# A change to a kernel

A Trainium2 kernel in Tile for eight cores. Each change is traced through the code before it is run; then its result is given, and at the end why.

## The inputs

From the reference program:

~~~python
kernel_name = 'mk_adaln_d2_jaxref_r8_0a9a56'
~~~

The reference program's inputs, by name, type and shape, before any split over the cores:

~~~text
L0_attn_x: bfloat16 [4, 512, 128]
L0_attn_Wqkv: bfloat16 [384, 128]
L0_attn_Wout: bfloat16 [128, 128]
L0_attn_bout: bfloat16 [128]
L0_ffn_rms_w: bfloat16 [128]
L0_ffn_gate_w: bfloat16 [8, 128]
L0_ffn_W1: bfloat16 [8, 128, 512]
L0_ffn_b1: bfloat16 [8, 512]
L0_ffn_W2: bfloat16 [8, 512, 128]
L0_ffn_b2: bfloat16 [8, 128]
L0_c: bfloat16 [4, 128]
L0_wmod: bfloat16 [128, 768]
L1_attn_past_states: bfloat16 [2, 1, 256, 128]
L1_attn_Wq: bfloat16 [128, 128]
L1_attn_bq: bfloat16 [128]
L1_attn_Wk: bfloat16 [128, 128]
L1_attn_bk: bfloat16 [128]
L1_attn_Wv: bfloat16 [128, 128]
L1_attn_bv: bfloat16 [128]
L1_attn_Wo: bfloat16 [128, 128]
L1_attn_bo: bfloat16 [128]
L1_attn_Wrq: bfloat16 [128, 128]
L1_attn_brq: bfloat16 [128]
L1_attn_Wrk: bfloat16 [128, 128]
L1_attn_brk: bfloat16 [128]
L1_attn_Wrv: bfloat16 [128, 128]
L1_attn_brv: bfloat16 [128]
L1_attn_Wg: bfloat16 [256, 128]
L1_attn_bg: bfloat16 [128]
L1_ffn_Wg: bfloat16 [128, 8]
L1_ffn_W1: bfloat16 [8, 128, 512]
L1_ffn_W3: bfloat16 [8, 128, 512]
L1_ffn_W2: bfloat16 [8, 512, 128]
L1_c: bfloat16 [4, 128]
L1_wmod: bfloat16 [128, 768]
~~~

## The kernel

This version passes the check below.

~~~python
import contextlib
import numpy as np
import concourse.bass as bass
import concourse.tile as tile
from concourse import mybir
from concourse.libnrt import (
    PhysicalAddress,
    get_dma_mask_from_physical,
    logical_to_physical_core_id,
)
F32 = mybir.dt.float32
BF = mybir.dt.bfloat16
FH = mybir.dt.float16
ALU = mybir.AluOpType
ACTF = mybir.ActivationFunctionType
AX = mybir.AxisListType
SCALE = 8.0 ** -0.5
NEG = -1.0e30
def input_shard_spec():
    b = ("core_a", "core_b")
    return {
        "L0_attn_x": (b, None, None),
        "L0_c": (b, None),
        "L1_c": (b, None),
    }
def _tables():
    cols = {}
    parts = []
    off = 0
    def add(name, a):
        nonlocal off
        a = np.asarray(a, np.float32)
        cols[name] = (off, a.shape[1])
        parts.append(a)
        off += a.shape[1]
    p = np.arange(128)
    r = p % 32
    add("ident", np.eye(128))
    add("sgq", -1.0 * ((r >= 8) & (r < 16))[:, None])
    sk = -1.0 * ((r >= 16) & (r < 24))
    add("sgk", (sk + (r == 24) + (r == 25))[:, None])
    add("hm", np.stack([p // 32 == j for j in range(4)], 1))
    add("aug", np.stack([r == 24, r == 25], 1))
    add("e0", np.broadcast_to(p[:, None] == 0, (128, 128)))
    add("iota8", np.broadcast_to(np.arange(8), (128, 8)))
    mk = np.zeros((2, 128, 64), np.float32)
    mq = np.zeros((2, 128, 256), np.float32)
    for c in range(2):
        a = np.arange(64)
        mk[c] = np.where(p[:, None] <= 2 * a[None] + c, 0.0, NEG)
        mq[c] = np.where(np.arange(256)[None] <= 2 * p[:, None] + c, 0.0, NEG)
    common = np.concatenate(parts, 1)
    return common, cols, np.concatenate([mk, mq], 2)
class Ordered:
    def __init__(self, tc, eng):
        self.tc, self.eng, self.after = tc, eng, None
    def __getattr__(self, name):
        f = getattr(self.eng, name)
        def call(*a, **k):
            r = f(*a, **k)
            if self.after is not None and hasattr(r, "ins"):
                info = mybir.DependencyInfo(mybir.DependencyClass.NoSync, mybir.DependencyReason.DATA)
                self.tc.add_manual_dep(r.ins, self.after.ins.name, info, reason="issue order")
            return r
        return call
def kernel(tc, ins, outs):
    nc = tc.nc
    out = outs[0]
    G = nc.gpsimd
    V, S, T = Ordered(tc, nc.vector), Ordered(tc, nc.scalar), Ordered(tc, nc.tensor)
    common, cols, percore = _tables()
    groups = [list(range(8))]
    NCOM = common.shape[1]
    com_d = nc.inline_tensor(common, name="com_tab")
    per_d = nc.inline_tensor(percore, name="per_tab")
    pid = nc.partition_id()
    par = pid % 2
    st = contextlib.ExitStack()
    with st:
        wp = st.enter_context(tc.sbuf_pool(name="w", bufs=1))
        sp = st.enter_context(tc.sbuf_pool(name="s", bufs=2))
        pmx = st.enter_context(tc.psum_pool(name="pmx", bufs=3))
        pex = st.enter_context(tc.psum_pool(name="pex", bufs=2))
        po = st.enter_context(tc.psum_pool(name="po", bufs=1))
        pm = st.enter_context(tc.psum_pool(name="pm", bufs=2))
        def bmx():
            return pmx.tile([128, 512], F32, name="mx")
        def bex():
            return pex.tile([128, 512], F32, name="ex")
        def misc(dt=F32):
            return pm.tile([128, 512 if dt == F32 else 1024], dt, name="misc")
        x0 = ins["L0_attn_x"]
        SY = nc.sync
        def load(name, shape, ap, eng=None, dt=BF):
            t = wp.tile(shape, dt, name=name)
            (eng or SY).dma_start(out=t[:], in_=ap)
            return t
        def col(name, v, eng=None):
            return load(name, [128, 1], v.rearrange("(d o) -> d o", o=1), eng)
        xf = load("xf", [128, 4, 128], x0[0].rearrange("(t p) d -> p t d", p=128))
        com = load("com", [128, NCOM], com_d[:, :], S, F32)
        c0 = load("c0", [128, 1], ins["L0_c"].rearrange("o k -> k o"))
        wqkv = load("wqkv", [128, 3, 128], ins["L0_attn_Wqkv"].rearrange("(s e) d -> e s d", s=3), S)
        wmod0 = load("wmod0", [128, 768], ins["L0_wmod"][:, :])
        per = load("per", [128, 320], per_d[bass.ds(par, 1)].rearrange("o p f -> (o p) f"), G, F32)
        xo = load("xo", [128, 2, 128], x0[0].rearrange("(b a c) d -> a c b d", c=2, b=2)[:, bass.ds(par, 1)].rearrange("a c b d -> a (c b) d"), G)
        wout = load("wout", [128, 128], ins["L0_attn_Wout"][:, :])
        gatew = load("gatew", [8, 128], ins["L0_ffn_gate_w"][:, :])
        bout_bc = load("bout_bc", [128, 128], ins["L0_attn_bout"].rearrange("(o d) -> o d", o=1).to_broadcast([128, 128]))
        rmsw = col("rmsw", ins["L0_ffn_rms_w"])
        past = load("past", [128, 4, 128], ins["L1_attn_past_states"].rearrange("q b (t p) d -> p (q b t) d", p=128))
        wl = {}
        c1 = load("c1", [128, 1], ins["L1_c"].rearrange("o k -> k o"))
        wmod1 = load("wmod1", [128, 768], ins["L1_wmod"][:, :])
        for n in ("Wrk", "Wrv", "Wq", "Wk", "Wv", "Wo", "Wrq"):
            wl[n] = load("l1" + n, [128, 128], ins["L1_attn_" + n][:, :])
        wg2 = load("wg2", [128, 2, 128], ins["L1_attn_Wg"].rearrange("(s d) e -> d s e", s=2))
        bl = {}
        for n in ("bv", "bo", "brv", "bg"):
            bl[n] = col("l1" + n, ins["L1_attn_" + n])
        wgate1 = load("wgate1", [128, 8], ins["L1_ffn_Wg"][:, :])
        b1p = wp.tile([128, 512], BF, name="b1p")
        b2p = wp.tile([128, 1024], BF, name="b2p")
        biasq = wp.tile([128, 2, 512], BF, name="biasq")
        mpl_s, mpl_r, mpad = [], [], []
        for blk in range(2):
            a = wp.tile([128, 4, 4, 32], FH, name=f"mpls{blk}")
            V.memset(a[:], 0.0)
            mpl_s.append(a)
            a = wp.tile([128, 4, 4, 32], FH, name=f"mplr{blk}")
            V.memset(a[:], 0.0)
            mpl_r.append(a)
            a = wp.tile([128, 128], FH, name=f"mpad{blk}")
            V.memset(a[:], 0.0)
            mpad.append(a)
        pts = [wp.tile([128, 512], FH, name=f"pt{i}") for i in range(8)]
        pt_n = [0]
        def next_pt(kind):
            pt_n[0] += 1
            return pts[pt_n[0] % 4 + 4 * kind] if kind < 2 else pts[pt_n[0] % 8]
        va0 = wp.tile([128, 4, 16, 17], FH, name="va0")
        var = wp.tile([128, 4, 16, 17], FH, name="var")
        va1 = wp.tile([128, 4, 16, 17], FH, name="va1")
        for a in (va0, var, va1):
            V.memset(a[:, :, :, 16:17], 1.0)
        V.memset(b1p[:], 0.0)
        mh = wp.tile([128, 8], F32, name="mh")
        G.memset(mh[:], -0.5)
        kz0 = wp.tile([128, 16, 512], FH, name="kz0")
        kzr = wp.tile([128, 16, 512], FH, name="kzr")
        for i in range(4):
            G.memset(kz0[:, 4 * i:4 * i + 4].rearrange("p a b -> p (a b)").bitcast(F32), 0.0)
        zero = wp.tile([128, 1], F32, name="zero")
        V.memset(zero[:], 0.0)
        for i, t in enumerate(pts):
            if i < 4:
                V.memset(t[:].rearrange("p (a k) -> p a k", a=2)[:, :, 0:64], 0.0)
            else:
                V.memset(t[:, 0:64], 0.0)
        w1 = load("w1", [128, 8, 512], ins["L0_ffn_W1"].rearrange("e d f -> d e f"))
        w2 = load("w2", [128, 8, 4, 128], ins["L0_ffn_W2"].rearrange("e (f c) d -> f e c d", c=4))
        SY.dma_start(out=b1p[0:8, :], in_=ins["L0_ffn_b1"][:, :])
        f1 = load("f1", [128, 8, 512], ins["L1_ffn_W1"].rearrange("e d f -> d e f"))
        def tab(name):
            o, n = cols[name]
            return com[:, o:o + n]
        hT1 = wp.tile([128, 2, 2, 128], FH, name="hT1")
        hTp = wp.tile([128, 2, 2, 128], FH, name="hTp")
        every = wp.tile([128, 2, 8, 128], BF, name="every")
        S.activation(every[:].rearrange("p k r d -> p (k r d)").bitcast(F32), com[:, 0:1].to_broadcast([128, 1024]), ACTF.Copy, scale=0.0)
        cc = st.enter_context(tc.collective(replica_groups=groups, shared_outs=[hTp[:], every[:]], sems=4))
        sem_x = cc.sems[0:2]
        sem_g = cc.sems[2:4]
        idf = tab("ident")
        idb = wp.tile([128, 128], BF, name="idb")
        V.tensor_copy(idb[:], idf)
        sgq, sgk, aug, iota8, hm = tab("sgq"), tab("sgk"), tab("aug"), tab("iota8"), tab("hm")
        acopy = lambda o, i: S.activation(o, i, ACTF.Copy)
        idh = wp.tile([128, 128], FH, name="idh")
        acopy(idh[:], idf)
        hmb = wp.tile([128, 4, 128], FH, name="hmb")
        acopy(hmb[:], hm.unsqueeze(2).to_broadcast([128, 4, 128]))
        mkb = wp.tile([128, 64], BF, name="mkb")
        mqb = wp.tile([128, 256], BF, name="mqb")
        e0 = wp.tile([128, 128], BF, name="e0")
        mark = {}
        def rstd(ms_ap, n, eps, nm):
            r = sp.tile([128, n], F32, name=f"r{n}{nm}")
            v = sp.tile([128, n], F32, name=f"v{n}{nm}")
            mark["eps"] = V.tensor_scalar(v[:], ms_ap, eps, None, ALU.add)
            G.tensor_tensor(r[:], v[:], mh[:, 0:n], ALU.pow)
            return r
        def stats(aps, nm):
            n = len(aps)
            bs = sp.tile([128, n, 6], F32, name=f"bs{n}{nm}")
            mv = sp.tile([128, n, 2], F32, name=f"mv{n}{nm}")
            for i, a in enumerate(aps):
                V.bn_stats(bs[:, i], a)
                V.bn_aggr(mv[:, i], bs[:, i])
            return mv
        def lnorm(dst_list, aps, nm):
            mv = stats(aps, nm)
            r = rstd(mv[:, :, 1], len(aps), 1e-5, nm)
            if nm == "a":
                G.tensor_scalar(one[:], r[:, 0:1], 0.0, 1.0, ALU.mult, ALU.add)
            for i, a in enumerate(aps):
                mark["z"] = V.tensor_scalar(dst_list[i], a, mv[:, i, 0:1], r[:, i:i + 1], ALU.subtract, ALU.mult)
        one = wp.tile([128, 1], F32, name="one")
        zf = wp.tile([128, 4, 128], F32, name="zf")
        lnorm([zf[:, i] for i in range(4)], [xf[:, i] for i in range(4)], "a")
        gcopy = lambda o, i: G.tensor_scalar(o, i, one[:], None, ALU.mult)
        gcopy(mqb[:], per[:, 64:320])
        gcopy(mkb[:], per[:, 0:64])
        gzero = lambda o: gcopy(o, zero[:].to_broadcast([128, o.shape[1]]))
        gzero(b2p[:].bitcast(F32))
        gzero(biasq[:].rearrange("p a b -> p (a b)").bitcast(F32))
        SY.dma_start(out=b2p[0:1, :], in_=ins["L0_ffn_b2"].rearrange("(o e) d -> o (e d)", o=1))
        for i, n in enumerate(("bq", "brq")):
            for r in range(3):
                SY.dma_start(out=biasq[0:1, i].rearrange("p (h z) -> p h z", z=32)[:, :, 8 * r:8 * r + 8],
                             in_=ins["L1_attn_" + n].rearrange("(o h e) -> o h e", o=1, e=8))
        def mods(ct, wm, nm):
            sg = sp.tile([128, 1], F32, name="sg")
            S.activation(sg[:], ct[:], ACTF.Tanh, scale=0.5)
            sc = sp.tile([128, 1], F32, name="sc")
            hc = sp.tile([128, 1], F32, name="hc")
            V.tensor_scalar(hc[:], ct[:], 0.5, None, ALU.mult)
            V.scalar_tensor_tensor(sc[:], sg[:], 1.0, hc[:], ALU.add, ALU.mult)
            s3 = wp.tile([128, 3], BF, name="s3" + nm)
            rs = sp.tile([128, 1], F32, name="rs_")
            V.tensor_copy(s3[:, 0:1], sc[:])
            V.tensor_tensor(rs[:], sc[:], s3[:, 0:1], ALU.subtract)
            V.tensor_copy(s3[:, 1:2], rs[:])
            V.tensor_tensor(s3[:, 2:3], rs[:], s3[:, 1:2], ALU.subtract)
            ps = misc()
            for s in range(6):
                for k in range(3):
                    T.matmul(ps[:, s:s + 1], wm[:, s * 128:(s + 1) * 128], s3[:, k:k + 1], start=(k == 0), stop=(k == 2))
            mt = wp.tile([128, 6], F32, name="mt" + nm)
            V.tensor_copy(mt[:], ps[:, 0:6])
            V.tensor_scalar(mt[:, 1:2], mt[:, 1:2], 1.0, None, ALU.add)
            if nm == "1":
                V.tensor_scalar(mt[:, 4:5], mt[:, 4:5], 1.0, None, ALU.add)
            s0 = 2 if nm == "0" else 5
            n = 768 - 128 * s0
            mr = wp.tile([128, 6 - s0, 128], F32, name="mr" + nm)
            ps = misc()
            for k in range(3):
                T.matmul(ps[:, 0:n], s3[:, k:k + 1].to_broadcast([128, 128]), wm[:, 128 * s0:768], start=(k == 0), stop=(k == 2))
            S.activation(mr[:].rearrange("p s d -> p (s d)"), ps[:, 0:n], ACTF.Copy)
            def clampg(g, n, neg=-0.25):
                a = sp.tile([128, n], F32, name=f"cga{n}")
                b = sp.tile([128, n], F32, name=f"cgb{n}")
                V.tensor_scalar(b[:], g, neg, None, ALU.min)
                V.scalar_tensor_tensor(a[:], g, 0.25, b[:], ALU.max, ALU.subtract)
                V.scalar_tensor_tensor(a[:], g, 0.0, a[:], ALU.is_ge, ALU.mult)
                V.tensor_tensor(g, a[:], b[:], ALU.add)
            if nm == "1":
                clampg(mt[:, 2:3], 1)
                clampg(mr[:, 0], 128)
                return mt, mr
            def finish():
                pos = wp.tile([128, 1], F32, name="pos")
                V.tensor_scalar(pos[:], hf[:, 256:257], 0.0, 1.0, ALU.mult, ALU.add)
                neg = wp.tile([128, 1], F32, name="neg")
                V.tensor_scalar(neg[:], pos[:], -0.25, None, ALU.mult)
                V.tensor_scalar(mr[:, 2], mr[:, 2], pos[:], None, ALU.add)
                clampg(mr[:, 0], 128, neg[:])
                clampg(mr[:, 3], 128, neg[:])
            return mt, mr, finish
        mt0, mr0, mods0_end = mods(c0, wmod0, "0")
        def replicate(name, src, eng):
            t = wp.tile([128, 4, 4, 32], BF, name=name)
            G.memset(t[:, :, :, 24:32], 0.0)
            for r in range(3):
                eng(t[:, :, :, 8 * r:8 * r + 8], src.rearrange("p (g j e) -> p g j e", g=4, j=4))
            return t
        def trps(src, n=128):
            ps = misc(BF)
            T.transpose(ps[:, 0:n], src, idb[0:n, 0:n])
            return ps[:, 0:n]
        wq0 = replicate("wq0", trps(wqkv[:, 0]), acopy)
        wk0 = replicate("wk0", trps(wqkv[:, 1]), acopy)
        wv0 = wp.tile([128, 128], BF, name="wv0")
        acopy(wv0[:], trps(wqkv[:, 2]))
        woutT = wp.tile([128, 128], F32, name="woutT")
        acopy(woutT[:], trps(wout[:]))
        gwT = wp.tile([128, 8], F32, name="gwT")
        acopy(gwT[:], trps(gatew[:], 8))
        gcopy(e0[:], tab("e0"))
        e2 = wp.tile([128, 128], BF, name="e2")
        G.tensor_scalar(e2[:], tab("e0"), one[:], 2.0, ALU.mult, ALU.mult)
        wrk1 = replicate("wrk1", wl["Wrk"][:], gcopy)
        wk1 = replicate("wk1", wl["Wk"][:], gcopy)
        wq1 = replicate("wq1", wl["Wq"][:], gcopy)
        wrq1 = replicate("wrq1", wl["Wrq"][:], gcopy)
        wo1 = wp.tile([128, 128], F32, name="wo1")
        gcopy(wo1[:], wl["Wo"][:])
        wgt = wp.tile([128, 8], F32, name="wgt")
        gcopy(wgt[:], wgate1[:])
        for i in range(8):
            gzero(kzr[:, 2 * i:2 * i + 2].rearrange("p a b -> p (a b)").bitcast(F32))
        def ksplit(dst, ps, np_):
            t = sp.tile([128, 512], FH, name="kst")
            n = 512 // np_
            for p in range(np_):
                S.activation(t[:, n * p:n * p + n], ps[:, n * p:n * p + n], ACTF.Identity, bias=aug[:, p:p + 1])
            V.scalar_tensor_tensor(dst, t[:], sgk[:, 0:1], ps, ALU.mult, ALU.add)
        def vsplit(va, kb, n, ps):
            v = ps.rearrange("p (k h e) -> p k h e", k=n, h=16)
            for k in range(n):
                S.activation(va[:, kb + k, :, 0:8], v[:, k], ACTF.Copy)
                V.tensor_tensor(va[:, kb + k, :, 8:16], v[:, k], va[:, kb + k, :, 0:8], ALU.subtract)
        def qsplit(ps):
            t = sp.tile([128, 512], FH, name="qst")
            q = sp.tile([128, 4, 128], FH, name="qs")
            for i in range(2):
                c_ = slice(256 * i, 256 * i + 256)
                S.activation(t[:, c_], ps[:, c_], ACTF.Copy)
                V.scalar_tensor_tensor(q[:, 2 * i:2 * i + 2].rearrange("p g q -> p (g q)"), t[:, c_], sgq[:, 0:1], ps[:, c_], ALU.mult, ALU.add)
            return q
        def qmask(q):
            m = sp.tile([128, 4, 4, 128], FH, name="qm")
            for g in range(2):
                V.tensor_tensor(m[:, g], q[:, g].unsqueeze(1).to_broadcast([128, 4, 128]), hmb[:], ALU.mult)
            for j in range(4):
                S.activation(m[:, 2:4, j], q[:, 2:4], ACTF.Copy, scale=hm[:, j:j + 1])
            return m[:].rearrange("p g j q -> p (g j) q")
        def attn_half(st_, ks, blk):
            qs, qm = st_["q"], st_["qm"]
            mpl = mpl_s[blk]
            cq = sp.tile([128, 4, 128], FH, name="cq")
            st_["cq"] = cq
            mh2 = sp.tile([128, 2, 4, 4], F32, name="mh2")
            for hf_ in range(2):
                for un in range(8):
                    b = bmx()
                    g, j = un // 2, 2 * un % 4
                    for i in range(2):
                        T.matmul(b[:, 256 * i:256 * i + 256], qm[:, 2 * un + i], ks[:, g, 256 * hf_:256 * hf_ + 256], start=True, stop=True)
                    V.tensor_reduce(mh2[:, hf_, g, j:j + 2], b[:].rearrange("p (a t) -> p a t", a=2), AX.X, ALU.max, negate=True)
                    if hf_ and un % 4 == 3:
                        V.tensor_tensor(mpl[:, g - 1:g + 1, :, 24], mh2[:, 0, g - 1:g + 1], mh2[:, 1, g - 1:g + 1], ALU.min)
                        max_rows(mpl, g, cq, qs)
                    yield
        def max_rows(mpl, g, cq, qs):
            mps = misc()
            for i, k in enumerate((g - 1, g)):
                T.matmul(mps[:, i * 128:(i + 1) * 128], mpl[:, k].rearrange("p j z -> p (j z)"), idh[:], start=True, stop=True)
            V.tensor_tensor(cq[:, g - 1:g + 1], mps[:, 0:256].rearrange("p (g q) -> p g q", q=128), qs[:, g - 1:g + 1], ALU.add)
        def attn_max(st_, qa, ka, P, causal, blk):
            qs = st_["q"]
            mpl = (mpl_s if P == 1 else mpl_r)[blk]
            cq = sp.tile([128, 4, 128], FH, name="cq")
            st_["cq"] = cq
            small = causal and blk == 0
            for un in range(8 if small else 16):
                b = bmx()
                if small:
                    for i in range(2):
                        h = 2 * un + i
                        T.matmul(b[:, 256 * i:256 * i + 256], idb[:], mqb[:], start=True, stop=False)
                        T.matmul(b[:, 256 * i:256 * i + 256], qa(h), ka(h)[:, 0:256], start=False, stop=True)
                    h0, n = 2 * un, 2
                else:
                    h0, n = un, 1
                    if causal:
                        T.matmul(b[:, 256:512], idb[:], mqb[:], start=True, stop=False)
                        T.matmul(b[:, 256:512], qa(h0), ka(h0)[:, 256:512], start=False, stop=True)
                        T.matmul(b[:, 0:256], qa(h0), ka(h0)[:, 0:256], start=True, stop=True)
                    else:
                        T.matmul(b[:], qa(h0), ka(h0), start=True, stop=True)
                g, j = h0 // 4, h0 % 4
                if P == 2:
                    V.tensor_reduce(mpl[:, g, j, 24:26], b[:].rearrange("p (q t) -> p q t", q=2), AX.X, ALU.max, negate=True)
                else:
                    V.tensor_reduce(mpl[:, g, j:j + n, 24], b[:].rearrange("p (a t) -> p a t", a=n), AX.X, ALU.max, negate=True)
                if (h0 + n) % 8 == 0:
                    max_rows(mpl, g, cq, qs)
                yield
        def attn_exp(key, st_, kz, va, P, causal, blk):
            cq = st_["cq"]
            t1 = sp.tile([128, 2, 2, 16, 8], F32, name="t1")[:, 0:P]
            small = causal and blk == 0
            kind = (0 if small else 1) if causal else 2
            for p in range(P):
                ot = po.tile([128, 512], F32, name="o")
                o = ot[:, 0:272].rearrange("p (h e) -> p h e", h=16)
                oc = lambda h, kb: h if P == 1 else 8 * (kb // 2) + h % 8
                pend = []
                for un in range(8 if small or P == 2 else 16):
                    if small:
                        pcs = [(256 * i + 128 * s, 2 * un + i, 1 - s, 64 * (1 - s)) for i in range(2) for s in range(2)]
                    elif causal:
                        pcs = [(128 * s, un, 3 - s, 64 * (s == 0)) for s in range(4)]
                    elif P == 2:
                        pcs = [(256 * i + 128 * s, 8 * p + 2 * (un // 2) + i, 2 * (un % 2) + s, 0) for i in range(2) for s in range(2)]
                    else:
                        pcs = [(128 * s, un, s, 0) for s in range(4)]
                    b = bex()
                    for c_, h, kb, q0 in pcs:
                        diag = causal and kb >= (0 if small else 2)
                        T.matmul(b[:, c_ + q0:c_ + 128], kz[:, h, kb * 128:(kb + 1) * 128], cq[:, h // 4, q0:128], start=True, stop=not diag)
                        if diag:
                            T.matmul(b[:, c_ + q0:c_ + q0 + 64], idb[:], mkb[:], start=False, stop=True)
                    pt = next_pt(kind)
                    if small:
                        v = lambda t: t[:].rearrange("p (a k) -> p a k", a=2)[:, :, 64:256]
                    elif causal:
                        v = lambda t: t[:, 64:512]
                    else:
                        v = lambda t: t[:]
                    S.activation(v(pt), v(b), ACTF.Exp, scale=SCALE)
                    def pv(pcs=pcs, pt=pt):
                        hs_ = [x[1] for x in pcs]
                        for k, (c_, h, kb, q0) in enumerate(pcs):
                            T.matmul(o[:, oc(h, kb)], pt[:, c_:c_ + 128], va[:, kb, h], start=(k == 0 or hs_[k - 1] != h),
                                     stop=(k == len(pcs) - 1 or hs_[k + 1] != h))
                    pend.append(pv)
                    if len(pend) > 2:
                        pend.pop(0)()
                    yield
                for f_ in pend:
                    f_()
                rc = sp.tile([128, 16], F32, name="rc")
                V.reciprocal(rc[:], o[:, :, 16])
                if P == 1:
                    V.tensor_tensor(t1[:, p].rearrange("p l h e -> p h l e"), o[:, :, 0:16].rearrange("p h (l e) -> p h l e", l=2),
                                    rc[:].unsqueeze(2).unsqueeze(3).to_broadcast([128, 16, 2, 8]), ALU.mult)
                else:
                    for i in range(2):
                        V.tensor_tensor(t1[:, i, :, 8 * p:8 * p + 8].rearrange("p l h e -> p h l e"),
                                        o[:, 8 * i:8 * i + 8, 0:16].rearrange("p h (l e) -> p h l e", l=2),
                                        rc[:, 8 * i:8 * i + 8].unsqueeze(2).unsqueeze(3).to_broadcast([128, 8, 2, 8]), ALU.mult)
                yield
            ps = misc()
            n = 2 * P
            tv = t1.rearrange("p a l h e -> p (a l) (h e)")
            for k in range(n):
                T.matmul(ps[:, 0:128], tv[:, k], idf, start=(k == 0), stop=(k == n - 1))
            st_["c"] = ps[:, 0:128]
            yield
        tp = misc()
        for i in range(4):
            T.transpose(tp[:, i * 128:(i + 1) * 128], zf[:, i], idf)
        hf = wp.tile([128, 512], F32, name="hf")
        hTs = wp.tile([128, 2, 512], FH, name="hTs")
        for c_ in (slice(0, 256), slice(256, 512)):
            S.activation(hTs[:, 0, c_], tp[:, c_], ACTF.Identity, scale=mt0[:, 1:2], bias=mt0[:, 0:1])
            V.tensor_scalar(hf[:, c_], tp[:, c_], mt0[:, 1:2], mt0[:, 0:1], ALU.mult, ALU.add)
            V.tensor_tensor(hTs[:, 1, c_], hf[:, c_], hTs[:, 0, c_], ALU.subtract)
        hq = wp.tile([128, 2, 2, 128], FH, name="hq")
        for l in range(2):
            V.tensor_copy(hq[:, l], hTs[:, l].rearrange("p (b a c) -> p c b a", c=2, b=2)[:, bass.ds(par, 1)].rearrange("p c b a -> p (c b) a"))
        def spread(kz, ks, g0, ng, c0_, n):
            kv = kz[:].rearrange("p (g j) k -> p j g k", j=4)
            for j in range(4):
                r_ = slice(32 * j, 32 * j + 32)
                SY.dma_start(out=kv[r_, j, g0:g0 + ng, c0_:c0_ + n], in_=ks[r_, g0:g0 + ng, c0_:c0_ + n])
        def keys(ks, kz, w, parts, aug_half, bank):
            for g in range(4):
                b = bank()
                for k, a in enumerate(parts):
                    T.matmul(b[:], w[:, g].rearrange("p j z -> p (j z)"), a, start=(k == 0), stop=(k == len(parts) - 1))
                ksplit(ks[:, g], b[:], 2 if aug_half else 1)
                if g % 2:
                    spread(kz, ks, g - 1, 2, 0, 512)
                yield
        def values(va, kb, w, parts):
            ps = misc()
            for i, pl in enumerate(parts):
                for k, a in enumerate(pl):
                    T.matmul(ps[:, i * 128:(i + 1) * 128], a, w, start=(k == 0), stop=(k == len(pl) - 1))
            vsplit(va, kb, len(parts), ps[:, 0:128 * len(parts)])
        ks0 = wp.tile([128, 4, 512], FH, name="ks0")
        kz1 = kz0
        xb = wp.tile([128, 2, 128], F32, name="xb")
        gab = wp.tile([128, 128], F32, name="gab")
        rmsf = wp.tile([128, 1], F32, name="rmsf")
        def l0_consts():
            mods0_end()
            V.tensor_tensor(woutT[:], woutT[:], mr0[:, 0], ALU.mult)
            V.tensor_tensor(gab[:], mr0[:, 0], bout_bc[:], ALU.mult)
            for blk in range(2):
                V.tensor_tensor(xb[:, blk], xo[:, blk], gab[:], ALU.add)
            V.tensor_copy(rmsf[:], rmsw[:])
        ksr = wp.tile([128, 4, 512], FH, name="ksr")
        prep = {}
        def prep_gen():
            prep["m1"] = mods(c1, wmod1, "1")
            yield
            tp = misc(BF)
            for i in range(4):
                T.transpose(tp[:, i * 128:(i + 1) * 128], past[:, i], idb[:])
            pT = wp.tile([128, 512], BF, name="pT")
            acopy(pT[:], tp[:, 0:512])
            yield
            yield from keys(ksr, kzr, wrk1, [pT[:]], True, bmx)
            bf = wp.tile([128, 4], F32, name="bf")
            for i, n in enumerate(("bv", "bo", "brv", "bg")):
                V.tensor_copy(bf[:, i:i + 1], bl[n][:])
            bop = wp.tile([128, 1], F32, name="bop")
            ps = misc()
            T.matmul(ps[:, 0:1], wl["Wo"][:], bl["bv"][:], start=True, stop=True)
            V.tensor_tensor(bop[:], ps[:, 0:1], bf[:, 1:2], ALU.add)
            bgh = wp.tile([128, 1], F32, name="bgh")
            V.tensor_scalar(bgh[:], bf[:, 3:4], 0.5, None, ALU.mult)
            prep["bop"], prep["bgh"], prep["brv"] = bop, bgh, bf[:, 2:3]
            yield
            values(var, 0, wl["Wrv"][:], [[pT[:, kb * 128:(kb + 1) * 128]] for kb in range(4)])
            yield
        x1 = wp.tile([128, 2, 128], F32, name="x1")
        x2 = wp.tile([128, 2, 128], F32, name="x2")
        x3 = wp.tile([128, 2, 128], F32, name="x3")
        def bc_mask(m8, pool):
            r = []
            for i in range(2):
                bv = pool()[:].rearrange("p (e q) -> p e q", e=4)
                for e in range(4):
                    T.matmul(bv[:, e], m8[:, 4 * i + e:4 * i + e + 1].to_broadcast([128, 128]), idh[:], start=True, stop=True)
                r.append(bv)
            return r
        def top8(lps):
            lg = lps
            v8 = sp.tile([128, 8], F32, name="v8")
            i8 = sp.tile([128, 8], mybir.dt.uint32, name="i8")
            V.max(v8[:], lg)
            V.max_index(i8[:], v8[:], lg)
            i8f = sp.tile([128, 8], F32, name="i8f")
            V.tensor_copy(i8f[:], i8[:])
            return lg, v8, i8f
        def exchange(blk):
            for arm in tc.SwitchCoreId([mybir.EngineType.Pool], n=512):
                lg = arm.logical
                peer = lg - lg % 8 + ((lg % 8) ^ 1)
                pd = logical_to_physical_core_id(peer, arm.node_id_4, trn_type="TRN2")
                ps_ = logical_to_physical_core_id(lg, arm.node_id_4, trn_type="TRN2")
                pa = PhysicalAddress.from_phys(pd)
                mask = get_dma_mask_from_physical(ps_, pd)
                cc.remote_dma(hTp[:, blk], hT1[:, blk], remote_sem=sem_x[blk], pid=pa.pnc, routing_id=pa.rid, dma_engine_mask=mask)
        def l0_query(st_, blk):
            ps = misc()
            for g in range(4):
                for l in range(2):
                    T.matmul(ps[:, g * 128:(g + 1) * 128], wq0[:, g].rearrange("p j z -> p (j z)"), hq[:, l, blk], start=(l == 0), stop=(l == 1))
            st_["q"] = qsplit(ps[:])
            st_["qm"] = qmask(st_["q"])
        def l0_tail(st_, blk):
            ct = sp.tile([128, 128], F32, name="ct")
            acopy(ct[:], st_["c"])
            yield
            ps = misc()
            T.matmul(ps[:, 0:128], ct[:], woutT[:], start=True, stop=True)
            yield
            V.tensor_tensor(x1[:, blk], ps[:, 0:128], xb[:, blk], ALU.add)
            z = sp.tile([128, 128], F32, name="z")
            mv = stats([x1[:, blk]], "b")
            r = rstd(mv[:, :, 1], 1, 1e-5, "b")
            V.scalar_tensor_tensor(z[:], x1[:, blk], mv[:, 0, 0:1], mr0[:, 2], ALU.subtract, ALU.mult)
            yield
            V.scalar_tensor_tensor(z[:], z[:], r[:], mr0[:, 1], ALU.mult, ALU.add)
            ms = sp.tile([128, 1], F32, name="ms")
            zq = sp.tile([128, 128], F32, name="zq")
            S.activation(zq[:], z[:], ACTF.Square, scale=128.0 ** -0.5, accum_out=ms[:])
            r = rstd(ms[:], 1, 1e-6, "c")
            yield
            zh = sp.tile([128, 128], F32, name="zh")
            mark["zh"] = V.tensor_scalar(zh[:], z[:], r[:], None, ALU.mult)
            yield
            tp = misc()
            T.transpose(tp[:, 0:128], zh[:], idf)
            xn = sp.tile([128, 128], F32, name="xn")
            S.activation(xn[:], tp[:, 0:128], ACTF.Copy, scale=rmsf[:])
            xs = sp.tile([128, 2, 128], FH, name="xs")
            V.tensor_scalar(xs[:, 0], tp[:, 0:128], rmsf[:], None, ALU.mult)
            yield
            V.tensor_tensor(xs[:, 1], xn[:], xs[:, 0], ALU.subtract)
            yield
            ps = misc()
            T.matmul(ps[:, 0:8], xn[:], gwT[:], start=True, stop=True)
            lg, v8, i8f = top8(ps[:, 0:8])
            yield
            nm = sp.tile([128, 1], F32, name="nm")
            V.tensor_scalar(nm[:], v8[:, 0:1], -1.0, None, ALU.mult)
            ex = sp.tile([128, 8], F32, name="ex")
            se = sp.tile([128, 1], F32, name="se")
            S.activation(ex[:], lg, ACTF.Exp, bias=nm[:], accum_out=se[:])
            rs = sp.tile([128, 1], F32, name="rs")
            V.reciprocal(rs[:], se[:])
            mp = mpad[blk]
            V.tensor_scalar(mp[:, 0:8], iota8, i8f[:, 0:1], None, ALU.is_equal)
            mw = sp.tile([128, 8], F32, name="mw")
            V.tensor_scalar(mw[:], mp[:, 0:8], rs[:], 0.5, ALU.mult, ALU.mult)
            yield
            mb = bc_mask(mp[:, 0:8], bmx)
            ps = misc()
            T.matmul(ps[:, 0:128], mp[:], idh[:], start=True, stop=True)
            mbs = sp.tile([128, 8, 128], FH, name="mbs")
            xm = sp.tile([128, 2, 8, 128], FH, name="xm")
            for i in range(2):
                h_ = slice(4 * i, 4 * i + 4)
                acopy(mbs[:, h_], mb[i])
                for l in range(2):
                    V.tensor_tensor(xm[:, l, h_], mbs[:, h_], xs[:, l].unsqueeze(1).to_broadcast([128, 4, 128]), ALU.mult)
                yield
            mT = sp.tile([128, 128], FH, name="mT")
            acopy(mT[:], ps[:, 0:128])
            hp = misc()
            hs = sp.tile([128, 2, 4, 128], FH, name="hs")
            hsv = hs[:].rearrange("p l c q -> p l (c q)")
            th = sp.tile([128, 512], F32, name="th")
            hsf = sp.tile([128, 512], F32, name="hsf")
            def w1_part(fc):
                for e in range(8):
                    for l in range(2):
                        T.matmul(hp[:, fc * 128:(fc + 1) * 128], w1[:, e].rearrange("p (f c) -> p c f", c=4)[:, fc], xm[:, l, e], start=(e == 0 and l == 0), stop=False)
                    if e == 3:
                        yield
                T.matmul(hp[:, fc * 128:(fc + 1) * 128], b1p[:].rearrange("p (f c) -> p c f", c=4)[:, fc], mT[:], start=False, stop=True)
                yield
            def silu_half(k):
                c_ = slice(256 * k, 256 * k + 256)
                S.activation(th[:, c_], hp[:, c_], ACTF.Tanh, scale=0.5)
                V.scalar_tensor_tensor(hsf[:, c_], th[:, c_], 1.0, hp[:, c_], ALU.add, ALU.mult)
                acopy(hsv[:, 0, c_], hsf[:, c_])
                V.tensor_tensor(hsv[:, 1, c_], hsf[:, c_], hsv[:, 0, c_], ALU.subtract)
            yield from w1_part(0)
            yield from w1_part(1)
            silu_half(0)
            yield from w1_part(2)
            yield from w1_part(3)
            silu_half(1)
            yield
            b = [bex(), bex()]
            for k in range(2):
                for g in range(2):
                    if k == 0:
                        T.matmul(b[g][:], e2[:], b2p[:, 512 * g:512 * g + 512], start=True, stop=False)
                    for l in range(2):
                        for fc in (2 * k, 2 * k + 1):
                            st_["w2"] = T.matmul(b[g][:].rearrange("p (e d) -> p e d", e=4), hs[:, l, fc], w2[:, 4 * g:4 * g + 4, fc], start=False, stop=(k == 1 and l == 1 and fc == 3))
                        yield
            bv = lambda e: b[e // 4][:, (e % 4) * 128:(e % 4 + 1) * 128]
            acc = [sp.tile([128, 128], F32, name=f"acc{i}") for i in range(2)]
            for e in range(4):
                if e < 2:
                    V.tensor_scalar(acc[e][:], bv(e), mw[:, e:e + 1], None, ALU.mult)
                else:
                    V.scalar_tensor_tensor(acc[e % 2][:], bv(e), mw[:, e:e + 1], acc[e % 2][:], ALU.mult, ALU.add)
            yield
            for e in range(4, 8):
                V.scalar_tensor_tensor(acc[e % 2][:], bv(e), mw[:, e:e + 1], acc[e % 2][:], ALU.mult, ALU.add)
            st_["acc"] = V.tensor_tensor(acc[1][:], acc[0][:], acc[1][:], ALU.add)
            t = sp.tile([128, 128], F32, name="t0")
            V.tensor_tensor(t[:], acc[1][:], mr0[:, 3], ALU.mult)
            st_["x2"] = V.tensor_tensor(x2[:, blk], t[:], x1[:, blk], ALU.add)
            yield
            z1 = sp.tile([128, 128], F32, name="z")
            lnorm([z1[:]], [x2[:, blk]], "d")
            st_["eps"], st_["z"] = mark["eps"], mark["z"]
            yield
            tp = misc()
            T.transpose(tp[:, 0:128], z1[:], idf)
            yield
            h1 = sp.tile([128, 128], F32, name="h1")
            mt1 = prep["m1"][0]
            S.activation(hT1[:, blk, 0], tp[:, 0:128], ACTF.Identity, scale=mt1[:, 1:2], bias=mt1[:, 0:1])
            V.tensor_scalar(h1[:], tp[:, 0:128], mt1[:, 1:2], mt1[:, 0:1], ALU.mult, ALU.add)
            st_["hT"] = V.tensor_tensor(hT1[:, blk, 1], h1[:], hT1[:, blk, 0], ALU.subtract)
            exchange(blk)
            yield
        def adv(g, n=1000):
            for _ in range(n):
                try:
                    next(g)
                except StopIteration:
                    return
        def until(g, st_, key):
            while key not in st_:
                adv(g, 1)
        def merge(*jobs):
            tot = max(n for _, n in jobs)
            done = [0] * len(jobs)
            for t in range(1, tot + 1):
                for i, (g, n) in enumerate(jobs):
                    while done[i] * tot < n * t:
                        adv(g, 1)
                        done[i] += 1
        A = [{}, {}]
        f3, f2 = w1, w2
        ks1 = ks0
        def key_part(part, src):
            c_ = slice(128 * part, 128 * part + 128)
            b = bmx()
            for g in range(4):
                for l in range(2):
                    T.matmul(b[:, g * 128:(g + 1) * 128], wk1[:, g].rearrange("p j z -> p (j z)"), src[:, l], start=(l == 0), stop=(l == 1))
            t = sp.tile([128, 512], FH, name="kst")
            S.activation(t[:], b[:], ACTF.Identity, bias=aug[:, 0:1])
            V.scalar_tensor_tensor(ks1[:, :, c_], t[:].rearrange("p (g k) -> p g k", g=4), sgk[:, 0:1], b[:].rearrange("p (g k) -> p g k", g=4), ALU.mult, ALU.add)
            yield
        def val_part(part, src):
            values(va1, part, wl["Wv"][:], [[src[:, l] for l in range(2)]])
        def qproj(w, parts, bi):
            ps = misc()
            for g in range(4):
                for k, a in enumerate(parts):
                    T.matmul(ps[:, g * 128:(g + 1) * 128], w[:, g].rearrange("p j z -> p (j z)"), a, start=(k == 0), stop=False)
                T.matmul(ps[:, g * 128:(g + 1) * 128], biasq[:, bi, g * 128:(g + 1) * 128], e0[:], start=False, stop=True)
            return qsplit(ps[:])
        def l1_mid(st_, blk):
            bop = prep["bop"]
            ct = sp.tile([128, 128], F32, name="ct")
            acopy(ct[:], st_["c"])
            yield
            ps = misc()
            T.matmul(ps[:, 0:128], wo1[:], ct[:], start=True, stop=True)
            yield
            oT = sp.tile([128, 128], F32, name="oT")
            os_ = sp.tile([128, 2, 128], FH, name="os")
            S.activation(os_[:, 0], ps[:, 0:128], ACTF.Identity, bias=bop[:])
            V.tensor_scalar(oT[:], ps[:, 0:128], bop[:], None, ALU.add)
            V.tensor_tensor(os_[:, 1], oT[:], os_[:, 0], ALU.subtract)
            st_["q"] = qproj(wrq1, [os_[:, 0], os_[:, 1]], 1)
            st_["oT"], st_["os"] = oT, os_
            yield
        def l1_mix(st_, blk):
            oT, os_ = st_["oT"], st_["os"]
            mt1, bgh, brv = prep["m1"][0], prep["bgh"], prep["brv"]
            rT = sp.tile([128, 128], F32, name="rT")
            rTh = sp.tile([128, 128], FH, name="rTh")
            S.activation(rTh[:], st_["c"], ACTF.Identity, scale=0.5, bias=brv)
            V.tensor_scalar(rT[:], st_["c"], 0.5, brv, ALU.mult, ALU.add)
            yield
            ps = misc()
            for l in range(2):
                T.matmul(ps[:, 0:128], wg2[:, 0], os_[:, l], start=(l == 0), stop=False)
            T.matmul(ps[:, 0:128], wg2[:, 1], rTh[:], start=False, stop=True)
            tg = sp.tile([128, 128], F32, name="tg")
            S.activation(tg[:], ps[:, 0:128], ACTF.Tanh, scale=0.5, bias=bgh[:])
            df = sp.tile([128, 128], F32, name="df")
            V.tensor_tensor(df[:], rT[:], oT[:], ALU.subtract)
            V.tensor_scalar(df[:], df[:], mt1[:, 2:3], 0.5, ALU.mult, ALU.mult)
            og = sp.tile([128, 128], F32, name="og")
            V.tensor_scalar(og[:], oT[:], mt1[:, 2:3], None, ALU.mult)
            yield
            mx = sp.tile([128, 128], F32, name="mx")
            V.scalar_tensor_tensor(mx[:], tg[:], 1.0, df[:], ALU.add, ALU.mult)
            V.tensor_tensor(mx[:], mx[:], og[:], ALU.add)
            yield
            tp = misc()
            T.transpose(tp[:, 0:128], mx[:], idf)
            yield
            V.tensor_tensor(x3[:, blk], x2[:, blk], tp[:, 0:128], ALU.add)
            z = sp.tile([128, 128], F32, name="z")
            lnorm([z[:]], [x3[:, blk]], "e")
            yield
            tp = misc()
            T.transpose(tp[:, 0:128], z[:], idf)
            yield
            xf3 = sp.tile([128, 128], F32, name="xn")
            xn = sp.tile([128, 128], FH, name="xn3")
            V.tensor_scalar(xf3[:], tp[:, 0:128], mt1[:, 4:5], mt1[:, 3:4], ALU.mult, ALU.add)
            S.activation(xn[:], tp[:, 0:128], ACTF.Identity, scale=mt1[:, 4:5], bias=mt1[:, 3:4])
            st_["xn"] = xn
            yield
            ps = misc()
            T.matmul(ps[:, 0:8], xf3[:], wgt[:], start=True, stop=True)
            lg, v8, i8f = top8(ps[:, 0:8])
            yield
            dd = sp.tile([128, 1], F32, name="dd")
            V.tensor_tensor(dd[:], v8[:, 0:1], v8[:, 1:2], ALU.subtract)
            th = sp.tile([128, 1], F32, name="th1")
            S.activation(th[:], dd[:], ACTF.Tanh, scale=0.5)
            ma = sp.tile([128, 8], F32, name="ma")
            V.tensor_scalar(ma[:], iota8, i8f[:, 0:1], 0.5, ALU.is_equal, ALU.mult)
            mb_ = sp.tile([128, 8], F32, name="mb_")
            V.tensor_scalar(mb_[:], iota8, i8f[:, 1:2], 0.5, ALU.is_equal, ALU.mult)
            md = sp.tile([128, 8], F32, name="md")
            V.tensor_tensor(md[:], ma[:], mb_[:], ALU.subtract)
            V.tensor_tensor(ma[:], ma[:], mb_[:], ALU.add)
            m8 = sp.tile([128, 8], FH, name="m8")
            V.scalar_tensor_tensor(m8[:], md[:], th[:], ma[:], ALU.mult, ALU.add)
            yield
            mb = bc_mask(m8[:], bmx)
            xm = sp.tile([128, 2, 8, 128], FH, name="xm")[:, 0]
            for i in range(2):
                V.tensor_tensor(xm[:, 4 * i:4 * i + 4], mb[i], xn[:].unsqueeze(1).to_broadcast([128, 4, 128]), ALU.mult)
            st_["xm"] = xm
            yield
        def l1_ffn_a(st_, blk):
            xn = st_["xn"]
            st_["sl"] = []
            for e in range(8):
                b1 = bex()
                for fc in range(4):
                    T.matmul(b1[:, fc * 128:(fc + 1) * 128], f1[:, e].rearrange("p (f c) -> p c f", c=4)[:, fc], xn[:], start=True, stop=True)
                sl = kz1[:, 8 * blk + e]
                S.activation(sl, b1[:], ACTF.Silu)
                st_["sl"].append(sl)
                yield
        def l1_ffn_b(st_, blk):
            xm = st_["xm"]
            yt = po.tile([128, 512], F32, name="o")
            y = yt[:, 0:128]
            pend = []
            for e in range(8):
                b3 = bmx()
                for fc in range(4):
                    T.matmul(b3[:, fc * 128:(fc + 1) * 128], f3[:, e].rearrange("p (f c) -> p c f", c=4)[:, fc], xm[:, e], start=True, stop=True)
                g = ks1[:, e % 4].rearrange("p (c q) -> p c q", c=4)
                V.tensor_tensor(ks1[:, e % 4], b3[:], st_["sl"][e], ALU.mult)
                def last(e=e, g=g):
                    for fc in range(4):
                        T.matmul(y, g[:, fc], f2[:, e, fc], start=(e == 0 and fc == 0), stop=(e == 7 and fc == 3))
                pend.append(last)
                if e > 1:
                    pend.pop(0)()
                yield
            for f_ in pend:
                f_()
            t = sp.tile([128, 128], F32, name="t0")
            V.tensor_tensor(t[:], y, prep["m1"][1][:, 0], ALU.mult)
            V.tensor_tensor(every[:, blk, 0], t[:], x3[:, blk], ALU.add)
            yield
        def gather(blk):
            for arm in tc.SwitchCoreId([mybir.EngineType.Pool], n=512):
                lg = arm.logical
                rk = lg % 8
                if rk != 0:
                    pd = logical_to_physical_core_id(lg - rk, arm.node_id_4, trn_type="TRN2")
                    ps_ = logical_to_physical_core_id(lg, arm.node_id_4, trn_type="TRN2")
                    pa = PhysicalAddress.from_phys(pd)
                    mask = get_dma_mask_from_physical(ps_, pd)
                    cc.remote_dma(every[:, blk, rk], every[:, blk, 0], remote_sem=sem_g[blk], pid=pa.pnc, routing_id=pa.rid, dma_engine_mask=mask)
        def finish(blk):
            for arm in tc.SwitchCoreId([mybir.EngineType.Pool], n=512):
                if arm.logical % 8 == 0:
                    cc.wait_inc(sem_g[blk], 16 * 3 + 8 * 4, acquire=[every[:, blk]])
            SY.dma_start(out=out.rearrange("b (k a c) d -> k a b (c d)", c=2, k=2)[blk], in_=every[:, blk].rearrange("p (b c) d -> p b (c d)", c=2))
        B = [{}, {}]
        def l1_query(blk):
            B[blk]["q"] = qproj(wq1, [hT1[:, blk, l] for l in range(2)], 0)
            B[blk]["qm"] = qmask(B[blk]["q"])
        def l1_keys(blk):
            yield from key_part(2 * blk, hT1[:, blk])
            if not blk:
                l1_query(blk)
                yield
            cc.wait_inc(sem_x[blk], 16, acquire=[hTp[:, blk]])
            yield from key_part(2 * blk + 1, hTp[:, blk])
            spread(kz1, ks1, 0, 4, 256 * blk, 256)
        def l1_late():
            for blk in range(2):
                val_part(2 * blk, hT1[:, blk])
                yield
                val_part(2 * blk + 1, hTp[:, blk])
                yield
            l1_query(1)
            yield
        def l1_back(blk):
            yield from attn_exp("", B[blk], kz1, va1, 1, False, blk)
            yield from l1_mid(B[blk], blk)
        def l1_rec(blk):
            yield from attn_exp("", B[blk], kzr, var, 2, False, blk)
            yield from l1_mix(B[blk], blk)
        def l0_vals():
            values(va0, 0, wv0[:], [[hTs[:, l, kb * 128:(kb + 1) * 128] for l in range(2)] for kb in range(4)])
            yield
        def l0_back(blk):
            yield from attn_exp("", A[blk], kz0, va0, 1, True, blk)
            yield from l0_tail(A[blk], blk)
        k0 = keys(ks0, kz0, wk0, [hTs[:, 0], hTs[:, 1]], False, bex)
        m0, m1 = [attn_max(A[i], lambda h, i=i: A[i]["qm"][:, h], lambda h: ks0[:, h // 4], 1, True, i) for i in range(2)]
        l0_query(A[0], 0)
        adv(k0, 1)
        adv(m0, 1)
        adv(k0, 1)
        adv(m0, 2)
        adv(k0, 1)
        adv(m0, 2)
        adv(k0, 1)
        l0_query(A[1], 1)
        adv(m0, 2)
        adv(l0_vals())
        l0_consts()
        adv(m0)
        b0, b1 = l0_back(0), l0_back(1)
        merge((m1, 8), (b0, 8))
        pg = prep_gen()
        merge((m1, 8), (b0, 6), (b1, 6))
        merge((b1, 12), (b0, 8), (pg, 2))
        def behind(v, g, n=1, t=None):
            V.after, T.after = v, t
            adv(g, n)
            V.after = T.after = None
        merge((b1, 3), (b0, 4))
        behind(mark["eps"], pg)
        merge((b1, 1), (b0, 1))
        behind(mark["eps"], pg)
        merge((b1, 1), (b0, 1))
        behind(mark["zh"], pg)
        merge((b1, 7), (b0, 10))
        merge((b1, 10), (b0, 6))
        adv(b0)
        behind(A[0]["hT"], pg, 2)
        q0 = l1_keys(0)
        adv(b1, 2)
        adv(q0, 2)
        until(b1, A[1], "z")
        behind(A[1]["eps"], q0, 9, A[1]["w2"])
        m0 = attn_half(B[0], ks1, 0)
        behind(A[1]["z"], m0, 2, A[1]["w2"])
        adv(b1)
        SY.dma_start(out=f3[:], in_=ins["L1_ffn_W3"].rearrange("e d f -> d e f"))
        SY.dma_start(out=f2[:], in_=ins["L1_ffn_W2"].rearrange("e (f c) d -> f e c d", c=4))
        merge((l1_keys(1), 3), (m0, 4))
        m1 = attn_max(B[1], lambda h: B[1]["qm"][:, h], lambda h: ks1[:, h // 4], 1, False, 1)
        recm = lambda i: attn_max(B[i], lambda h: B[i]["q"][:, h // 4], lambda h: kzr[:, h], 2, False, i)
        e0_, e1_ = l1_back(0), l1_back(1)
        lt = l1_late()
        merge((m0, 6), (lt, 4))
        merge((m0, 4), (e0_, 4), (lt, 1))
        adv(m0), adv(lt)
        merge((m1, 6), (e0_, 12))
        merge((m1, 2), (e0_, 1))
        merge((m1, 8), (e0_, 4), (e1_, 6))
        adv(e0_), adv(m1), adv(pg)
        m0 = recm(0)
        r0, r1 = l1_rec(0), l1_rec(1)
        merge((m0, 5), (e1_, 10))
        merge((m0, 2), (e1_, 1))
        merge((m0, 9), (e1_, 4), (r0, 7))
        adv(e1_), adv(m0)
        m1 = recm(1)
        merge((m1, 6), (r0, 11))
        merge((m1, 4), (r0, 3))
        merge((m1, 6), (r0, 2), (r1, 6))
        adv(m1)
        merge((r1, 10), (r0, 4))
        merge((r1, 3), (r0, 4))
        adv(r0)
        fa, fb = l1_ffn_a(B[0], 0), l1_ffn_b(B[0], 0)
        merge((r1, 2), (fa, 4))
        merge((r1, 5), (fa, 4), (fb, 6))
        adv(fb)
        gather(0)
        fa, fb = l1_ffn_a(B[1], 1), l1_ffn_b(B[1], 1)
        adv(r1, 1)
        merge((r1, 3), (fa, 7))
        adv(r1), adv(fa)
        finish(0)
        adv(fb)
        gather(1)
        finish(1)
~~~

## The check

Each version is built for the chip and then run in the instruction-level simulator with its race detector on. The run must end, and the outputs must be finite and agree with the reference within bounds. A version can fail by a data race, a semaphore race, a deadlock, NaN or inf, wrong values, a read of memory that it has not written, or a refusal by the build. The simulator fills memory that was never written with NaN and refuses most reads of bytes that still belong to an earlier tile. Tile gives a tile its slot at its first write; tiles of one tag take their slots in the order in which the code first writes them, while other ready work may be reordered; a deadlock over slots is found when the kernel is built.

## Change 1, to the kernel above

~~~diff
--- before.py
+++ after.py
@@ -410,7 +410,7 @@
                         v = lambda t: t[:, 64:512]
                     else:
                         v = lambda t: t[:]
-                    S.activation(v(pt), v(b), ACTF.Exp, scale=SCALE)
+                    mark["exp"] = S.activation(v(pt), v(b), ACTF.Exp, scale=SCALE)
                     def pv(pcs=pcs, pt=pt):
                         hs_ = [x[1] for x in pcs]
                         for k, (c_, h, kb, q0) in enumerate(pcs):
@@ -924,14 +924,16 @@
         adv(m0), adv(lt)
         merge((m1, 6), (e0_, 12))
         merge((m1, 2), (e0_, 1))
-        merge((m1, 8), (e0_, 4), (e1_, 6))
+        adv(e0_, 4)
+        merge((m1, 8), (e1_, 6))
         adv(e0_), adv(m1), adv(pg)
         m0 = recm(0)
         r0, r1 = l1_rec(0), l1_rec(1)
         merge((m0, 5), (e1_, 10))
-        merge((m0, 2), (e1_, 1))
-        merge((m0, 9), (e1_, 4), (r0, 7))
-        adv(e1_), adv(m0)
+        adv(e1_)
+        adv(m0, 3)
+        merge((m0, 8), (r0, 7))
+        adv(m0)
         m1 = recm(1)
         merge((m1, 6), (r0, 11))
         merge((m1, 4), (r0, 3))
@@ -940,15 +942,16 @@
         merge((r1, 10), (r0, 4))
         merge((r1, 3), (r0, 4))
         adv(r0)
+        adv(r1, 9)
+        S.after = mark["exp"]
         fa, fb = l1_ffn_a(B[0], 0), l1_ffn_b(B[0], 0)
-        merge((r1, 2), (fa, 4))
-        merge((r1, 5), (fa, 4), (fb, 6))
+        merge((fa, 8), (fb, 6))
+        S.after = None
         adv(fb)
         gather(0)
         fa, fb = l1_ffn_a(B[1], 1), l1_ffn_b(B[1], 1)
-        adv(r1, 1)
-        merge((r1, 3), (fa, 7))
-        adv(r1), adv(fa)
+        adv(r1)
+        adv(fa)
         finish(0)
         adv(fb)
         gather(1)
~~~

### Trace

1. The diff, hunk by hunk.
 - `mark["exp"] = S.activation(v(pt), v(b), ACTF.Exp, ...)`: stores the handle of each exp; operands unchanged.
 - `adv(e0_, 4)` leaves the merge with `m1` and runs ahead of it. Touches `po` tag "o", `misc`, `sp` tags "qs", "qst", "os", "oT", "ct".
 - `adv(e1_)` runs before the rest of `m0`; `m0` goes 3, then 8 merged with 7 of `r0`. Same tags plus "cq".
 - Tail: `adv(r1, 9)` before the block 0 FFN; `S.after = mark["exp"]` over `merge((fa, 8), (fb, 6))`. Touches `pex`, `pmx`, `po`, `kz1`, `ks1`, "xn3", "xm".
 - Block 1: `adv(r1)`, `adv(fa)` in place of the merge.

2. The handle. `mark` is a dict made before `attn_exp` runs, and `S` is an `Ordered` whose call returns `r`. `V.after = mark["eps"]` already uses a handle obtained the same way, and the code reads `self.after.ins.name`. `__getattr__` is used only for missing names, and `after` is set in `__init__`, so `S.after = ...` sets a real field. The operands are sound.

3. Position of `e0_` at the second hunk. `attn_exp` with P=1, non-causal: 16 unit yields, one after `rc`, one after `c`; `l1_mid` adds 3, total 21. Earlier advances are 4+12+1 = 17, just past the `rc` yield. `adv(e0_, 4)` does yields 18 to 21, the end. `st_["c"]` lives in a `misc` slot (two slots) from 18 to the `acopy` in 19, with no other `misc` user emitted between. In yield 20 the projection `ps` is made and read in 21, followed by `qproj`'s `ps`: two live at most. No hold forms there.

4. Does the early `qproj` overwrite a "qs" tile still needed by `m1`? "qs" has 2 slots. Allocation order: l0 q0, l0 q1, l1 q0, l1 q1 (in `l1_late`, exhausted by `adv(lt)`), then rec q0. Rec q0 takes the slot of l1 q0, whose readers are `max_rows` and `qmask` of block 0, all emitted by `adv(m0)`. `m1` still needs l1 q1 at its unit 15; that is the other slot. "qm" gets no new tile. Closed by the two-slot alternation.

5. `e1_` within `merge((m1, 8), (e1_, 6))`. `m1` is already at 6+2 = 8 steps, so `max_rows` at un=7 has written `cq[:, 0:2]`. `e1_` units 0 to 5 read heads 0 to 5, `h // 4` at most 1: written. The next ten units come after `adv(m1)`, when groups 2 and 3 exist. `e1_`'s first `o` write is at its third unit (pending depth 2), and the single "o" slot was freed by `e0_`'s `t1` read at yield 17. That order holds.

6. Third hunk. `e1_` stands at 6+10 = 16; `adv(e1_)` does `rc`, `c` and `l1_mid`. Its `qproj` makes rec q1, taking the slot of l1 q1, last read by `m1`, which is finished in the code. `recm(0)` holds rec q0 in the other slot, bound as `qs` and through `B[0]["q"]`; only `B[1]["q"]` is rebound. "oT" and "os" each get their second tile here, and block 0's pair stays live for `r0`: two slots, two tiles.

7. Could `r0` read `cq` before `m0` writes it? `m0`: 5+3 = 8 steps, so unit 7 (`(7+1) % 8 == 0`) has issued `max_rows` for groups 0 and 1. In the merge `m0` goes first; `r0` does 7 units of p=0, un 0 to 6, heads `2*(un//2)+i` up to 7, groups 0 and 1. After 8 more steps `m0` is at 16 and groups 2, 3 exist; p=1 starts only later. `st_["cq"]` was rebound when `recm(0)` took its first step, before `r0` starts. The "cq" slot of `recm(0)` is that of the earlier block 0, read last by `e0_`'s finished units; block 1's, used by `e1_`, is the other. Every read has its writer.

8. "o" for `r0`: first written at `r0`'s third unit, after `e1_`'s `rc` and `t1` reads. With one slot the writes and releases are sequential in code order: e0, e1, r0 p=0. No cycle.

9. Tail counts. `r1` at the hunk: 6+10+3 = 19, that is 2×(8+1)+1, so `c` has just been put in `misc`. `r0`: 7+11+3+2+4+4 exceeds its 29, so it is finished; in the last unchanged merge `r0` ends by t=2 or 3 and does not need another `misc`. `adv(r1, 9)` does yields 20 to 28 (rT, tg, mx, transpose, x3, transpose, xn, gate, m8). `misc` users run in sequence with each consumer emitted before the second-next tile. Yield 29 (`bc_mask`, `xm`) remains for `adv(r1)`.

10. Does block 1's earlier `xn` displace block 0's before `fa` reads it? "xn3" is used only in `l1_mix`: exactly two tiles, two slots. B[0]'s stays. "xm" for B[1] comes after `adv(fb)` of block 0; its slot anyway is the second l0 tile's, not B[0]'s. The FP32 "xn" of block 0 was read by its gate matmul in `r0`. Closed.

11. `S.after` as a cycle. The last exp is `r1`, p=1, un=7, emitted before any `fa` instruction, on ScalarE. The Silu writes gain a NoSync edge to it. That exp needs a `pex` bank, `cq`, a `pt`; none depends on a Silu, since `fa`'s `bex()` tiles are written later in the same tag order. The Trainium skill states ScalarE's queue is strict FIFO, so an issue order on the same engine is consistent with it. `S.after = None` is restored afterwards.

12. `merge((fa, 8), (fb, 6))`: tot 8, `fa` first. t=1: fa 1, fb 1 reads `sl[0]`. t=4: fa 4, fb 3. t=8: fa 8, fb 6. `st_["sl"][e]` always exists. `B[0]["xm"]` was set by the finished `r0`. `y` takes "o" at e=2; `r1`'s last `o` was released at its yield 18. Silu writes `kz1[:, 0:8]`, read last by `e0_`/`e1_`; products go to `ks1[:, e % 4]`, read last by `m1`; dependencies on these are tracked by access.

13. Block 1: `adv(r1)` sets `B[1]["xm"]`; `adv(fa)` fills 8 `sl` entries in `kz1[:, 8:16]`; `fb` follows after `finish(0)`. Pool work of `r1` (the `pow`) is now emitted before `gather(0)`, ahead of the `finish(0)` wait. Semaphore counts `16 * 3 + 8 * 4` and the sends are untouched, and `gather(0)` still follows `adv(fb)`.

14. Weighing. Only issue order alters; every moved consumer keeps its producer earlier in the code, and slots alternate without a cycle. The riskiest new access is `r0`'s read of `cq` beside `m0`, closed by `adv(m0, 3)` bringing it to 8 steps. The forecast is a pass, with a slot cycle from the new ScalarE edges as the small remaining risk.

Verdict before the run: it passes the check (chance of passing: 92 in 100).

### Result

The version passed the check.

## Why change 1 passed

A near version read memory that it had not written, or went out of bounds:

~~~text
concourse.bass_interp.WorkerFailure: Worker process crashed during simulation: 1 (exit code 1), 2 (exit code 1), 3 (exit code 1), 4 (exit code 1), 7 (exit code 1), 8 (exit code 1)
Worker 1 raised RuntimeError: Attempt to read data for sbuf tensor cq_3043 (id: 239) accessed memory that's potentially conflicting with
- cq_2051 (line 332, id: 222)
(The other workers' errors are in this exception's `raised`, and on stderr
~~~

From that version to this one:

~~~diff
--- before.py
+++ after.py
@@ -932,5 +932,6 @@
         merge((m0, 5), (e1_, 10))
         adv(e1_)
-        merge((m0, 11), (r0, 7))
+        adv(m0, 3)
+        merge((m0, 8), (r0, 7))
         adv(m0)
         m1 = recm(1)
~~~

The tightest place is the read `cq[:, h // 4, q0:128]` by `r0` beside `m0`. In `recm(0)` the tile `cq` is written only by `max_rows`, first when `(h0 + n) % 8 == 0`, which is `m0`'s eighth unit; that call fills groups 0 and 1. After `merge((m0, 5), (e1_, 10))`, `adv(m0, 3)` brings `m0` to 8. The seven `r0` units then read heads 0 to 7, groups 0 and 1 only, and `m0`'s sixteenth unit, in the last round of that merge, writes groups 2 and 3 before the rest; `adv(m0)` then only ends the generator.

The near version had `merge((m0, 11), (r0, 7))` from 5. At t=1 `m0` has 6 units and `r0` already issues its first; by t=2 two `r0` units, heads 0 and 1, precede the first `max_rows` at t=3. Its message is a read of `cq_3043` whose bytes conflict with `cq_2051`, the earlier holder of the slot, whose line 332, counted by the diff's line numbers, is the `cq = sp.tile(...)` of `attn_half`: "cq" has two slots and `recm(0)` takes the one block 0 of `attn_half` used.

The deciding rule comes from the stated check: a tile gets its slot at its first write, and most reads of bytes still belonging to an earlier tile are refused, this one among them. The kernel before the change kept the order too: `m0` stood at 7, and `merge` advanced it to 8 before `r0`'s first unit.

The trace in hindsight. The forecast was right, and step 7 decided it: 5+3 = 8 units put `max_rows` ahead of `r0`. Step 13 is false in the "now" of "now emitted before `gather(0)`": before the change `r1` already had 19+2+5 = 26 steps there, and its `lnorm` is in step 24. The same step's "ahead of the `finish(0)` wait" would matter only if the wait held Pool; `cc.wait_inc` as called here executes nothing itself, and later accesses of `every[:, blk]` wait. Step 1 is false where it lists `po` tag "o" for `adv(e0_, 4)`: those are steps 18 to 21 of `e0_`, and its last read of "o" is in step 17. None of these affects the verdict. The pass settles, for the build and simulator, step 14's doubt about a slot cycle from the new ScalarE edges; a run on the chip is not run.

To carry over. When generators that share a tile are re-interleaved, count the producer's steps to its first write of each part of the tile and check that the consumer's first read of that part comes after it in emission order, including the order of jobs inside one merge round.
